# A change to a kernel

A Trainium2 kernel in raw Bass. Each change is traced through the code before it is run; then its result is given, and at the end why.

## The inputs

From the reference program:

~~~python
kernel_name = 'mk_conv_seq_d1_conv_nhwc64_3acdc1'
_drawn_inputs = setup_inputs
def setup_inputs(seed: int = 0):
    np.random.seed(seed)
    _w = jnp.asarray
    def _rec_inputs():
        import jax
        import jax.numpy as jnp
        _gk = jax.random.key(seed)
        x = -0.000125 + 0.9999 * jax.random.normal(jax.random.fold_in(_gk, 1), (8, 128, 512, 64), jnp.float32)
        return x
    x = _rec_inputs()
    def _L0_conv_setup():
        import jax, jax.numpy as jnp
        import numpy as np
        B, C, N, T = (8, 128, 512, 64)
        key = jax.random.key(seed)
        ks = jax.random.split(key, 16)
        s = 0.05
        return {'x': jax.random.normal(ks[0], (B, C, N, T), jnp.float32), 'W_w': jax.random.normal(ks[1], (C, C), jnp.float32) * s, 'W_b': jax.random.normal(ks[2], (C,), jnp.float32) * s, 'conv_w': jax.random.normal(ks[3], (C, C), jnp.float32) * s, 'conv_b': jax.random.normal(ks[4], (C,), jnp.float32) * s, 'theta': jax.random.normal(ks[5], (C, C), jnp.float32) * s, 'memory': jax.random.normal(ks[6], (N, C), jnp.float32) * s, 'a_vec': jax.random.uniform(ks[7], (2 * C, 1), jnp.float32) * s, 'cw': jax.random.normal(ks[8], (N, N), jnp.float32) * s, 'cwa': jax.random.normal(ks[9], (N, N), jnp.float32) * s, 'fc_w': jax.random.normal(ks[10], (1, 2), jnp.float32) * s, 'fc_b': jax.random.normal(ks[11], (1,), jnp.float32) * s, 'emb': jax.random.normal(ks[12], (1, C, N, 1), jnp.float32), 'cheb': jax.random.normal(ks[13], (1, N, N), jnp.float32)}
    _L0_conv_all = _L0_conv_setup()
    _L0_conv_in = {k: v for k, v in _L0_conv_all.items() if k in ('W_w', 'W_b', 'conv_w', 'conv_b', 'theta', 'memory', 'a_vec', 'cw', 'cwa', 'fc_w', 'fc_b', 'emb', 'cheb', )}
    del _L0_conv_all
    return {
        "x": x,
        "L0_conv_W_w": _L0_conv_in["W_w"],
        "L0_conv_W_b": _L0_conv_in["W_b"],
        "L0_conv_conv_w": _L0_conv_in["conv_w"],
        "L0_conv_conv_b": _L0_conv_in["conv_b"],
        "L0_conv_theta": _L0_conv_in["theta"],
        "L0_conv_memory": _L0_conv_in["memory"],
        "L0_conv_a_vec": _L0_conv_in["a_vec"],
        "L0_conv_cw": _L0_conv_in["cw"],
        "L0_conv_cwa": _L0_conv_in["cwa"],
        "L0_conv_fc_w": _L0_conv_in["fc_w"],
        "L0_conv_fc_b": _L0_conv_in["fc_b"],
        "L0_conv_emb": _L0_conv_in["emb"],
        "L0_conv_cheb": _L0_conv_in["cheb"],
    }
def setup_inputs(seed=0):
    import zlib
    import numpy as np
    out = dict(_drawn_inputs(seed))
    spreads = {}
    factors = {'L0_conv_W_w': 7.439,
     'L0_conv_W_b': 4.09,
     'L0_conv_conv_w': 3.678,
     'L0_conv_theta': 3.4,
     'L0_conv_memory': 200.0,
     'L0_conv_a_vec': 8.0,
     'L0_conv_cw': 8.0,
     'L0_conv_cwa': 200.0,
     'L0_conv_fc_w': 200.0,
     'L0_conv_conv_b': 8.0}
    for name, (base, spread) in spreads.items():
        noise = np.random.default_rng([zlib.crc32(name.encode()), seed]).standard_normal(out[name].shape)
        drawn = base * np.exp(spread * noise) if base else spread * noise
        out[name] = jnp.asarray(drawn.astype(out[name].dtype))
    for name, factor in factors.items():
        out[name] = (out[name] * factor).astype(out[name].dtype)
    return out
~~~

## The kernel

This version passes the check below. Parts that the changes do not touch are left out, as marked.

~~~python
from contextlib import ExitStack
import numpy as np
import concourse.bass as bass
from concourse import mybir
F32 = mybir.dt.float32
F32R = mybir.dt.float32r
ALU = mybir.AluOpType
ACT = mybir.ActivationFunctionType
AX = mybir.AxisListType
B, C, N, T = 8, 128, 512, 64
P = 128
NT = N // P
KEEP = int(N * 0.8)
SCALE = float(np.float32(1.0) / np.sqrt(np.float32(C)))
# ... lines 15 to 24 stand in the diff
MAKE = [49, 52, 10, 16]
# ... lines 26 to 37 stand in the diff
        tiles += [(1, i) for i in range(NT) if MAKE_1[i] + offset == u]
    else:
        tiles += [(b + 1, i) for i in (2, 3) if MAKE[i] + offset == u]
    return [(a, i) for a, i in tiles if 0 <= a < B]
def searching(b, u):
    start, spread = (SEARCH_1, SPREAD_1) if b + 1 == 1 else (SEARCH, SPREAD)
    if not 0 <= b + 1 < B:
        return []
    return [(b + 1, i, n) for i in range(NT) for n in range(ROUNDS) if start[i] + n * spread[i] // ROUNDS == u]
# ... lines 47 to 54 stand in the diff
    return [j for j in range(CHUNKS) if 11 * j // 8 + 2 == u]
def build(nc, x, xt, x_time, w_nat, w_t, w_b, theta_t, conv_t, conv_b, mem_t, a_vec, cw, cwa, fc, emb, out):
    with ExitStack() as ctx:
        def sb(name, shape, dt=F32):
            return ctx.enter_context(nc.sbuf_tensor(name, shape, dt))
        def ps(name, shape):
# ... lines 61 to 76 stand in the diff
        cw_sb = sb("cw_sb", [P, NT, N])
        cwa_sb = sb("cwa_sb", [P, NT, N])
        xs = sb("xs", [P, N])
        hT = sb("hT", [P, N])
        e_row = sb("e_row", [P, N])
        emb_sb = sb("emb_sb", [P, N])
        memT_sb = sb("memT_sb", [P, N])
        wT_sb = sb("wT_sb", [P, P])
        w_sb, thT_sb, cvT_sb, mixT = (work[:, WB - 1, 0, k * P:(k + 1) * P] for k in range(4))
# ... lines 86 to 91 stand in the diff
        wb_t = sb("wb_t", [P, 1])
        cb_sb = sb("cb_sb", [P, 1])
        a_sb = sb("a_sb", [P, 2])
        fc_sb = sb("fc_sb", [P, 3])
        low8 = sb("low8", [P, NT, 8])
        sneg = sb("sneg", [P, NT, 2])
        ssum = sb("ssum", [P, NT, 2])
        coef = sb("coef", [P, NT, 2])
        lneg = sb("lneg", [P, NT])
        lsum = sb("lsum", [P, NT])
# ... lines 102 to 110 stand in the diff
        xb_set = sem("xb_set")
        xb_landed = [sem(f"xb_landed{i}") for i in range(XN)]
        staged = [sem(f"staged{i}") for i in range(STAGE)]
        stored = [sem(f"stored{i}") for i in range(OB)]
        xh_ready = sem("xh_ready")
        xl_ready = sem("xl_ready")
        node_done = sem("node_done")
        yh_ready = sem("yh_ready")
        yl_ready = sem("yl_ready")
        mix_done = sem("mix_done")
        scaled_ready = sem("scaled_ready")
        row_done = sem("row_done")
        summed = sem("summed")
        pre = sem("pre")
        pre_sb = sem("pre_sb")
        bias_done = sem("bias_done")
        bias_ready = sem("bias_ready")
        h_ps = sem("h_ps")
        folded = sem("folded")
        h_sb = sem("h_sb")
        wh_ps = sem("wh_ps")
        erow_ready = sem("erow_ready")
        wh1_ready = sem("wh1_ready")
        s_done = sem("s_done")
        relu_done = sem("relu_done")
# ... lines 136 to 142 left out
        lexp_done = sem("lexp_done")
        lrec_ready = sem("lrec_ready")
        prob_ready = sem("prob_ready")
        masked = sem("masked")
        ahi_ready = sem("ahi_ready")
# ... lines 148 to 155 stand in the diff
            return CHUNKS * (r + 1 if r == 0 else r)
# ... lines 157 to 203 stand in the diff
                if g < STEPS:
# ... lines 205 to 211 stand in the diff
        @block.tensor
        def _(pe):
            pe.wait_ge(weights_in, N_WEIGHTS)
            nc.tensor.matmul(ps_adj[:, 0, 0:P], thT_sb[:, :], cvT_sb[:, :], start=True, stop=True).then_inc(pre, 1)
            pe.wait_ge(pre_sb, 1)
# ... lines 217 to 232 stand in the diff
                banks = wh_banks(r)
                nc.tensor.matmul(banks[:, 1, :], a_sb[:, 1:2].to_broadcast([P, P]), hT[:, :], start=True, stop=True)
                for i in range(NT):
                    last = nc.tensor.matmul(banks[:, 0, i:i + 1], hT[:, i * P:(i + 1) * P], a_sb[:, 0:1], start=True, stop=True)
                last.then_inc(wh_ps, 1)
            def scores(a, i):
                if a == 0 and i == 0:
                    pe.wait_ge(h_sb, 1)
                elif i == 0:
                    pe.wait_ge(erow_ready, a + 1)
                    pe.wait_ge(wh1_ready, a + 1)
                else:
                    pe.wait_ge(relu_done, a * NT + i)
                if a > 0 and i == (0 if a == 1 else 2):
                    pe.wait_ge(bias_ready, a)
                h_i = hT[:, i * P:(i + 1) * P]
                nc.tensor.matmul(ps_adj[:, 0, :], h_i, memT_sb[:, :], start=True, stop=True)
# ... lines 250 to 286 stand in the diff
                    nc.tensor.matmul(ps_adj[:, 1, :], pb_split[:, 0, :], lo, start=False, stop=False)
# ... lines 288 to 315 stand in the diff
        @block.scalar
        def _(act):
            act.wait_ge(pre, 1)
            nc.scalar.mul(mixT[:, :], ps_adj[:, 0, 0:P], -1.0).then_inc(pre_sb, 1)
            act.wait_ge(pre, 2)
            nc.scalar.copy(pT[:, :], ps_adj[:, 1, 0:P]).then_inc(pre_sb, 1)
            act.wait_ge(pre_sb, 2)
            nc.scalar.copy(p_split[:, 0, :], pT[:, :]).then_inc(pre_sb, 1)
            nc.scalar.mul(wb_t[:, :], wb_sb[:, :], float(T))
            act.wait_ge(pre, 3)
# ... lines 326 to 340 stand in the diff
            def relu(a, i):
                act.wait_ge(s_done, a * NT + i + 1)
                if i >= WB:
                    act.wait_ge(logit_sum, a * NT + i - WB + 1)
                nc.scalar.activation(work[:, i % WB, :, :].rearrange("p s m -> p (s m)"), ps_adj[:, :, :].rearrange("p s m -> p (s m)"), ACT.Relu, scale=SCALE).then_inc(relu_done, 1)
            def exps(a, i):
                act.wait_ge(sneg_ready, a * NT + i + 1)
                w = work[:, i % WB, :, :]
                nc.scalar.activation(w[:, 0, :], w[:, 0, :], ACT.Exp, bias=sneg[:, i, 0:1], accum_out=ssum[:, i, 0:1])
                nc.scalar.activation(w[:, 1, :], w[:, 1, :], ACT.Exp, bias=sneg[:, i, 1:2], accum_out=ssum[:, i, 1:2]).then_inc(exp_done, 1)
            def scale_second(a, i):
                act.wait_ge(coef_ready, a * NT + i + 1)
                w = work[:, i % WB, 1, :]
                nc.scalar.activation(w, w, ACT.Identity, bias=fc_sb[:, 2:3], scale=coef[:, i, 1:2]).then_inc(second_ready, 1)
            def row_exp(a, i):
                act.wait_ge(lneg_ready, a * NT + i + 1)
                nc.scalar.activation(prob[:, i, :], prob[:, i, :], ACT.Exp, bias=lneg[:, i:i + 1], accum_out=lsum[:, i:i + 1]).then_inc(lexp_done, 1)
            def normalise(a, i):
# ... lines 359 to 364 stand in the diff
                nc.scalar.copy(adj_hi[:, a % 2, i, :], prob[:, i, :]).then_inc(ahi_ready, 1)
            def side(b, u):
                for a, i in making(b, u, 1):
                    relu(a, i)
                for a, i in making(b, u, 3):
                    exps(a, i)
                for a, i in making(b, u, 5):
                    scale_second(a, i)
                for a, i in making(b, u, 9):
                    row_exp(a, i)
                for a, i in making(b, u, 11):
                    normalise(a, i)
                for a, i in masking(b, u, 1):
# ... lines 378 to 387 stand in the diff
                    if g >= XS:
                        act.wait_ge(node_done, g - XS + 1)
# ... lines 390 to 412 stand in the diff
                    side(b, u)
                    split_x(g + 2)
                    side(b, u + 1)
        @block.gpsimd
        def _(pool):
            x_flat = x.rearrange("b q c k n -> (b q) c k n")
# ... lines 419 to 434 stand in the diff
                pool.wait_ge(scaled_ready, g + 1)
                for s in range(2):
# ... lines 437 to 454 stand in the diff
        @block.vector
        def _(dve):
            V = nc.vector
            steps = [0]
            def step(instruction):
                steps[0] += 1
                instruction.then_inc(dve_step, 1)
                return steps[0]
            def after(n):
# ... lines 464 to 473 stand in the diff
            def score_max(a, i):
                dve.wait_ge(relu_done, a * NT + i + 1)
                V.tensor_reduce(sneg[:, i, :], work[:, i % WB, :, :], AX.X, ALU.max, negate=True).then_inc(sneg_ready, 1)
            def coefficients(a, i):
                dve.wait_ge(exp_done, a * NT + i + 1)
                after(step(V.reciprocal(coef[:, i, :], ssum[:, i, :])))
                step(V.tensor_scalar(coef[:, i, 0:1], coef[:, i, 0:1], fc_sb[:, 0:1], None, ALU.mult))
                V.tensor_scalar(coef[:, i, 1:2], coef[:, i, 1:2], fc_sb[:, 1:2], None, ALU.mult).then_inc(coef_ready, 1)
# ... lines 482 to 487 stand in the diff
                step(V.scalar_tensor_tensor(prob[:, i, :], e_row[:, :], wh1[:, i:i + 1], cw_sb[:, i, :], ALU.add, ALU.mult))
            def attention(a, i):
                w0, w1 = work[:, i % WB, 0, :], work[:, i % WB, 1, :]
                dve.wait_ge(second_ready, a * NT + i + 1)
                dve.wait_ge(coef_ready, a * NT + i + 1)
                after(step(V.scalar_tensor_tensor(w0, w0, coef[:, i, 0:1], w1, ALU.mult, ALU.add)))
                V.tensor_tensor(w0, w0, cwa_sb[:, i, :], ALU.mult).then_inc(attn_ready, 1)
            def row_max(a, i):
                dve.wait_ge(logit_sum, a * NT + i + 1)
                V.tensor_reduce(lneg[:, i:i + 1], prob[:, i, :], AX.X, ALU.max, negate=True).then_inc(lneg_ready, 1)
            def row_reciprocal(a, i):
                dve.wait_ge(lexp_done, a * NT + i + 1)
                after(step(V.reciprocal(rec[:, i:i + 1], lsum[:, i:i + 1])))
                V.tensor_scalar(lrec[:, i:i + 1], rec[:, i:i + 1], -1.0, None, ALU.mult).then_inc(lrec_ready, 1)
            replaced = {}
            def smallest(a, i, n):
                if n == 0:
                    dve.wait_ge(prob_ready, a * NT + i + 1)
                    values = prob[:, i, :]
                else:
                    after(replaced[a, i, n - 1])
                    values = rest[:, i, :]
                found = step(V.max(low8[:, i, :], values))
                if n == ROUNDS - 1:
                    after(found)
                    found = step(V.memset(low8[:, i, DROP - 8 * n:8], MARK))
# ... lines 514 to 519 stand in the diff
                after(replaced[a, i, ROUNDS - 1])
                V.scalar_tensor_tensor(prob[:, i, :], rest[:, i, :], MARK, prob[:, i, :], ALU.is_gt, ALU.mult).then_inc(masked, 1)
            def low_adj(a, i):
                dve.wait_ge(ahi_ready, a * NT + i + 1)
# ... lines 524 to 532 stand in the diff
                    mark(a, i, n, step_of_max)
                for a, i in making(b, u, 2):
                    score_max(a, i)
                for a, i in making(b, u, 3):
                    first_term(a, i)
                for a, i in making(b, u, 4):
                    coefficients(a, i)
                for a, i in making(b, u, 6):
                    attention(a, i)
                for a, i in making(b, u, 8):
                    row_max(a, i)
                for a, i in making(b, u, 10):
                    row_reciprocal(a, i)
                for a, i in masking(b, u, 0):
                    apply_mask(a, i)
                for a, i in masking(b, u, 2):
                    low_adj(a, i)
                r = b + 2
                if 1 < r < B:
                    for j in chunks_at(u):
                        add_time(r, j)
                if r < B and u == project_wh_at(r) + 1:
                    take_wh1(r)
            def split_y(g):
# ... lines 557 to 584 stand in the diff
                    side(b, u + 1)
def kernel(**inputs):
    from concourse import bacc
    from concourse.bass_utils import run_bass_kernel_spmd
    v = {k: np.asarray(w) for k, w in inputs.items()}
    x = v["x"][:, :, ::-1, :]
# ... lines 591 to 597 stand in the diff
        ("w_b", v["L0_conv_W_b"].reshape(C, 1)),
        ("theta_t", t(v["L0_conv_theta"])),
        ("conv_t", t(v["L0_conv_conv_w"])),
        ("conv_b", v["L0_conv_conv_b"].reshape(C, 1)),
        ("mem_t", t(v["L0_conv_memory"][::-1])),
        ("a_vec", t(v["L0_conv_a_vec"].reshape(2, C))),
        ("cw", v["L0_conv_cw"][::-1, ::-1]),
        ("cwa", v["L0_conv_cwa"][::-1, ::-1]),
        ("fc", np.concatenate([v["L0_conv_fc_w"].reshape(1, 2), v["L0_conv_fc_b"].reshape(1, 1)], axis=1)),
        ("emb", v["L0_conv_emb"].reshape(C, N)[:, ::-1]),
# ... lines 608 to 610 left out
    for name, w in data:
        w = np.ascontiguousarray(w)
        arrays[name + "_dram"] = w
        args.append(nc.dram_tensor(name + "_dram", w.shape, mybir.dt.from_np(w.dtype), kind="ExternalInput").ap())
    out = nc.dram_tensor("out_dram", (B, T // 2, C, 2, N), F32, kind="ExternalOutput").ap()
# ... lines 616 to 618 left out
    return np.ascontiguousarray(o.transpose(0, 2, 4, 1, 3).reshape(B, C, N, T)[:, :, ::-1, :])
~~~

## The check

Each version is built for the chip and then run in the instruction-level simulator with its race detector on. The run must end, and the outputs must be finite and agree with the reference within bounds. A version can fail by a data race, a semaphore race, a deadlock, NaN or inf, wrong values, a read of memory that it has not written, or a refusal by the build. The simulator fills memory that was never written with NaN and refuses most reads of bytes that still belong to an earlier tile.

## Change 1, to the kernel above

~~~diff
--- before.py
+++ after.py
@@ -15,10 +15,13 @@
 PAIRS = T // 2
 STEPS = B * PAIRS
 UNITS = 2 * PAIRS
+FIRST = PAIRS
 XT, XS, YB, YP, OB, XN, WB = 3, 3, 3, 2, 3, 3, 3
 CN = 16
 CHUNKS = N // CN
 STAGE = 5
+ADDED = 22
+GROUPS = CN * T // P
 DROP = N - KEEP
 ROUNDS = (DROP + 7) // 8
 MARK = -2.0
@@ -26,12 +29,13 @@
 SEARCH = [0, 0, 30, 30]
 SPREAD = [30, 30, 30, 30]
 MASK = [31, 32, 60, 61]
-MAKE_1 = [5, 8, 22, 26]
-SEARCH_1 = [20, 20, 38, 38]
-SPREAD_1 = [18, 18, 20, 20]
-MASK_1 = [38, 39, 59, 60]
+MAKE_1 = [2, 5, 18, 24]
+SEARCH_1 = [16, 16, 39, 39]
+SPREAD_1 = [23, 23, 22, 22]
+MASK_1 = [39, 40, 61, 61]
 PROJECT_H, PROJECT_WH = 45, 47
-PROJECT_WH_0 = 50
+PROJECT_H_1, PROJECT_WH_0 = 48, 50
+MIXED_EARLY = 11
 def making(b, u, offset):
     tiles = [(b + 2, i) for i in (0, 1) if b + 2 != 1 and MAKE[i] + offset == u]
     if b + 1 == 1:
@@ -47,8 +51,24 @@
 def masking(b, u, offset):
     start = MASK_1 if b + 1 == 1 else MASK
     return [(b + 1, i) for i in range(NT) if 0 <= b + 1 < B and start[i] + offset == u]
+def project_h_at(r):
+    return PROJECT_H_1 if r == 1 else PROJECT_H
 def project_wh_at(r):
-    return PROJECT_WH_0 if r == 0 else PROJECT_WH
+    return PROJECT_WH_0 if r in (0, 1) else PROJECT_WH
+def mixing_at(b, u):
+    if b == -2:
+        return [MIXED_EARLY + k for k in range(2) if u == 53 + k]
+    return [j for j in range(MIXED_EARLY + 2, CHUNKS) if b == -1 and u == 2 * (j - MIXED_EARLY - 2)]
+def taking_at(b, u):
+    if b == -2:
+        return [MIXED_EARLY - 1] if u == 47 else []
+    return [j for j in range(MIXED_EARLY, CHUNKS) if b == -1 and u == 2 * (j - MIXED_EARLY)]
+def adding_at(b, u):
+    if b == -2:
+        return {45: [0, 1], 50: [2], 53: [3], 57: [4]}.get(u, [])
+    return [k for k in range(5, ADDED) if b == -1 and u == 2 * (k - 5)]
+def folding_at(b, u):
+    return [k for k in range(ADDED, CHUNKS) if b == -1 and u == 38 + k - ADDED]
 def chunks_at(u):
     return [j for j in range(CHUNKS) if 11 * j // 8 == u]
 def refills_at(u):
@@ -61,16 +81,11 @@
             return ctx.enter_context(nc.psum_tensor(name, shape, F32))
         def sem(name):
             return ctx.enter_context(nc.semaphore(name))
-        xt_in = sb("xt_in", [P, XT, 2, NT, P])
-        xt_hi = sb("xt_hi", [P, XS, 2, NT, P], F32R)
-        xt_lo = sb("xt_lo", [P, XS, 2, NT, P], F32R)
-        y_hi = sb("y_hi", [P, YB, 2, N], F32R)
-        y_lo = sb("y_lo", [P, YB, 2, N], F32R)
+        mixed = nc.dram_tensor("mixed_dram", (N, T, C), F32).ap()
+        xt_in = sb("xt_in", [P, XT, NT, 2, P])
         o_sb = sb("o_sb", [P, OB, 2, N])
         x_nat = sb("x_nat", [P, XN, 2, N])
         stage = sb("stage", [P, STAGE, CN, T])
-        adj_hi = sb("adj_hi", [P, 2, NT, N], F32R)
-        adj_lo = sb("adj_lo", [P, 2, NT, N], F32R)
         prob = sb("prob", [P, NT, N])
         work = sb("work", [P, WB, 2, N])
         rest = sb("rest", [P, NT, N])
@@ -86,6 +101,9 @@
         pT = sb("pT", [P, P])
         p_split = sb("p_split", [P, 2, P], F32R)
         pb_split = sb("pb_split", [P, 2, P], F32R)
+        column_sums = sb("column_sums", [P, N], F32R)
+        pb_rows = sb("pb_rows", [P, P], F32R)
+        parts = sb("parts", [P, P], F32R)
         bias_e = sb("bias_e", [P, 2, N])
         pb_row = sb("pb_row", [P, P])
         wb_sb = sb("wb_sb", [P, 1])
@@ -102,9 +120,27 @@
         lrec = sb("lrec", [P, NT])
         wh1 = sb("wh1", [P, NT])
         rec = sb("rec", [P, NT])
+        EARLY = 2 * 4 + 4 * XS
+        with nc.sbuf_tensor("early", [P, EARLY, 2, N], F32) as early:
+            pass
+        adj_hi = sb("adj_hi", [P, 2, NT, N], F32R)
+        adj_lo = sb("adj_lo", [P, 2, NT, N], F32R)
+        xt_hi = sb("xt_hi", [P, XS, NT, 2, P], F32R)
+        xt_lo = sb("xt_lo", [P, XS, NT, 2, P], F32R)
+        y_hi = sb("y_hi", [P, YB, 2, N], F32R)
+        y_lo = sb("y_lo", [P, YB, 2, N], F32R)
         ps_y = [ps(f"ps_y{i}", [P, 2, N]) for i in range(YP)]
         ps_out = ps("ps_out", [P, 2, N])
         ps_adj = ps("ps_adj", [P, 2, N])
+        first_in = [sem(f"first_in{j}") for j in range(CHUNKS)]
+        first_mixed = sem("first_mixed")
+        sums_high = sem("sums_high")
+        first_taken = sem("first_taken")
+        first_out_a = sem("first_out_a")
+        first_out_b = sem("first_out_b")
+        first_out_c = sem("first_out_c")
+        added_0 = sem("added_0")
+        added_1 = sem("added_1")
         weights_in = sem("weights_in")
         tables_in = sem("tables_in")
         xt_landed = [sem(f"xt_landed{i}") for i in range(XT)]
@@ -148,8 +184,27 @@
         alo_ready = sem("alo_ready")
         dve_step = sem("dve_step")
         N_WEIGHTS, N_TABLES = 16 * 9, 16 * 3
+        homes = [rest[:, 0:2, :], prob[:, 2:4, :], rest[:, 2:4, :]]
+        homes += [early[:, k, :, :] for k in (0, 1, 4, 5, 2, 3, 6, 7)]
+        homes += [early[:, k, :, :] for k in range(8, EARLY)]
+        homes += [o_sb[:, k, :, :] for k in range(OB)]
+        homes += [x_nat[:, k, :, :] for k in range(XN)]
+        homes += [xt_in[:, k, :, :, :].rearrange("p i s c -> p (i s c)").rearrange("p (s n) -> p s n", s=2) for k in range(XT)]
+        HOMES_A, HOMES_B = 3, 4
+        assert len(homes) == CHUNKS
+        def home(j):
+            return homes[j].rearrange("p s n -> p (s n)")
+        def mix_banks(j):
+            return ps_y[0] if j % 2 == 0 else ps_out
+        def first_banks(g):
+            return (ps_y[0], ps_y[1], ps_out)[g % 3]
+        added = bias_e
+        def stage_slot(c):
+            return (c - CHUNKS) % STAGE
+        def stage_count(c):
+            return 16 * ((c - CHUNKS) // STAGE + 1)
         def stage_slots(c):
-            return stage[:, c % STAGE, :, :].rearrange("p n t -> p (n t)").rearrange("p (k n) -> p k n", n=N)
+            return stage[:, stage_slot(c), :, :].rearrange("p n t -> p (n t)").rearrange("p (k n) -> p k n", n=N)
         def wh_banks(r):
             return ps_y[1] if r == 0 else ps_adj
         def sums_done(r):
@@ -157,47 +212,76 @@
         block = ctx.enter_context(nc.Block())
         @block.sync
         def _(sp):
-            xt_flat = xt.rearrange("b q p k i c -> (b q) p k i c")
+            xt_flat = xt.rearrange("b q p i k c -> (b q) p i k c")
+            x_flat = x.rearrange("b q c k n -> (b q) c k n")
             o_flat = out.rearrange("b q c k n -> (b q) c k n")
+            mixed_xt = mixed.rearrange("(i p) (q k) c -> q p i (k c)", p=P, k=2)
+            mixed_chunks = mixed.rearrange("(j n) (u g) c -> j (n u) (g c)", n=CN, g=GROUPS)
+            def load_first(j):
+                sp.dma_start(home(j), x_time[0, :, j * CN:(j + 1) * CN, :].rearrange("c n t -> c (n t)")).then_inc(first_in[j], 16)
+            def store_first(j):
+                sp.wait_ge(first_taken, j + 1)
+                landed = first_out_a if j < HOMES_A else first_out_b if j < HOMES_A + HOMES_B else first_out_c
+                sp.dma_start(mixed_chunks[j], home(j)).then_inc(landed, 16)
             def load_chunk(c):
                 if c >= B * CHUNKS:
                     return
                 before, r, j = c - STAGE, c // CHUNKS, c % CHUNKS
-                if 0 <= before < CHUNKS:
-                    sp.wait_ge(summed, before + 1)
-                elif CHUNKS <= before < 2 * CHUNKS:
-                    sp.wait_ge(folded, before - CHUNKS + 1)
+                if CHUNKS <= before < CHUNKS + ADDED:
+                    sp.wait_ge(added_0, max(1, before - CHUNKS))
+                    sp.wait_ge(added_1, max(1, before - CHUNKS))
+                elif CHUNKS + ADDED <= before < 2 * CHUNKS:
+                    sp.wait_ge(folded, before - CHUNKS - ADDED + 1)
                 elif before >= 2 * CHUNKS:
                     sp.wait_ge(summed, before - CHUNKS + 1)
                 if r == 1:
-                    sp.dma_start(stage_slots(c), x[1, j]).then_inc(staged[c % STAGE], 16)
+                    sp.dma_start(stage_slots(c), x[1, j]).then_inc(staged[stage_slot(c)], 16)
                 else:
-                    sp.dma_start(stage[:, c % STAGE, :, :], x_time[r, :, j * CN:(j + 1) * CN, :]).then_inc(staged[c % STAGE], 16)
+                    sp.dma_start(stage[:, stage_slot(c), :, :], x_time[r, :, j * CN:(j + 1) * CN, :]).then_inc(staged[stage_slot(c)], 16)
             def load_xt(g):
                 if g < STEPS:
                     if g >= XT:
                         sp.wait_ge(xl_ready, 2 * (g - XT + 1))
-                    sp.dma_start(xt_in[:, g % XT, :, :, :], xt_flat[g]).then_inc(xt_landed[g % XT], 16)
+                    if g < FIRST:
+                        sp.dma_start(xt_in[:, g % XT, :, :, :].rearrange("p i k c -> p i (k c)"), mixed_xt[g]).then_inc(xt_landed[g % XT], 16)
+                    else:
+                        sp.dma_start(xt_in[:, g % XT, :, :, :], xt_flat[g - FIRST]).then_inc(xt_landed[g % XT], 16)
+            def load_x(g):
+                if g < FIRST:
+                    if g >= XN:
+                        sp.wait_ge(row_done, 2 * (g - XN + 1))
+                    sp.dma_start(x_nat[:, g % XN, :, :], x_flat[g]).then_inc(xb_landed[g % XN], 16)
             def store(g):
                 sp.wait_ge(row_done, 2 * (g + 1))
                 sp.dma_start(o_flat[g], o_sb[:, g % OB, :, :]).then_inc(stored[g % OB], 16)
-            for c in range(STAGE):
-                load_chunk(c)
+            for j in range(STAGE):
+                load_first(j)
             for dst, src in ((w_sb, w_nat), (wT_sb, w_t), (thT_sb, theta_t), (cvT_sb, conv_t), (memT_sb, mem_t),
                              (wb_sb, w_b), (cb_sb, conv_b), (a_sb, a_vec)):
                 sp.dma_start(dst[:, :], src).then_inc(weights_in, 16)
             sp.dma_start(fc_sb[:, :], fc.to_broadcast([P, 3])).then_inc(weights_in, 16)
-            for c in range(STAGE, CHUNKS + STAGE):
-                load_chunk(c)
-                if c == CHUNKS - 1:
-                    sp.dma_start(emb_sb[:, :], emb).then_inc(tables_in, 16)
-                    for dst, src in ((cw_sb, cw), (cwa_sb, cwa)):
-                        sp.dma_start(dst[:, :, :], src.rearrange("(i p) m -> p i m", p=P)).then_inc(tables_in, 16)
-                    for g in range(XT):
-                        load_xt(g)
-            for u in range(UNITS):
-                for j in refills_at(u):
-                    load_chunk(CHUNKS + j + STAGE)
+            for j in range(STAGE, CHUNKS):
+                load_first(j)
+            sp.dma_start(emb_sb[:, :], emb).then_inc(tables_in, 16)
+            for dst, src in ((cw_sb, cw), (cwa_sb, cwa)):
+                sp.dma_start(dst[:, :, :], src.rearrange("(i p) m -> p i m", p=P)).then_inc(tables_in, 16)
+            for k in range(STAGE):
+                load_chunk(CHUNKS + k)
+            for j in range(CHUNKS):
+                store_first(j)
+                if j >= MIXED_EARLY:
+                    load_chunk(CHUNKS + STAGE + j - MIXED_EARLY)
+            for k in range(CHUNKS - MIXED_EARLY, CHUNKS - STAGE):
+                load_chunk(CHUNKS + STAGE + k)
+            sp.wait_ge(first_out_a, 16 * HOMES_A)
+            sp.wait_ge(first_out_b, 16 * HOMES_B)
+            sp.wait_ge(first_out_c, 16 * (CHUNKS - HOMES_A - HOMES_B))
+            for g in range(XT):
+                load_xt(g)
+            for g in range(XN):
+                load_x(g)
+            for k in range(STAGE):
+                load_chunk(2 * CHUNKS + k)
             load_xt(3)
             for g in range(STEPS + 3):
                 load_xt(g + 4)
@@ -205,7 +289,10 @@
                     for u in (2 * (g % PAIRS), 2 * (g % PAIRS) + 1):
                         for j in refills_at(u):
                             load_chunk((g // PAIRS + 2) * CHUNKS + j + STAGE)
-                if g >= 3:
+                if 0 <= g - 2 < FIRST:
+                    store(g - 2)
+                    load_x(g - 2 + XN)
+                if g - 3 >= FIRST:
                     store(g - 3)
             for k in range(OB):
                 sp.wait_ge(stored[k], 16 * ((STEPS - 1 - k) // OB + 1))
@@ -217,16 +304,31 @@
             nc.tensor.matmul(ps_adj[:, 1, 0:P], w_sb[:, :], mixT[:, :], start=True, stop=True).then_inc(pre, 1)
             pe.wait_ge(pre_sb, 2)
             nc.tensor.matmul(ps_adj[:, 0, 0:P], wb_sb[:, 0:1].to_broadcast([P, P]), mixT[:, :], start=True, stop=True).then_inc(pre, 1)
-            pe.wait_ge(pre_sb, 7)
+            def mix_first(j):
+                pe.wait_ge(first_in[j], 16)
+                if j >= 2:
+                    pe.wait_ge(first_taken, j - 1)
+                columns = home(j).rearrange("p (n g) -> p g n", g=GROUPS)
+                for k in range(GROUPS):
+                    last = nc.tensor.matmul(mix_banks(j)[:, k // 4, (k % 4) * P:(k % 4 + 1) * P], columns[:, k, :], pT[:, :], start=True, stop=True)
+                last.then_inc(first_mixed, 1)
             def project_h(r):
-                pe.wait_ge(summed, sums_done(r))
-                pe.wait_ge(relu_done, r * NT)
-                nc.tensor.matmul(ps_adj[:, 0, :], wT_sb[:, :], xs[:, :], start=True, stop=True).then_inc(h_ps, 1)
+                if r == 1:
+                    pe.wait_ge(added_0, ADDED - 1)
+                    pe.wait_ge(added_1, ADDED - 1)
+                    nc.tensor.matmul(ps_adj[:, 0, :], wT_sb[:, :], added[:, 0, :], start=False, stop=False)
+                    nc.tensor.matmul(ps_adj[:, 0, :], wT_sb[:, :], added[:, 1, :], start=False, stop=True).then_inc(h_ps, 1)
+                else:
+                    pe.wait_ge(summed, sums_done(r))
+                    pe.wait_ge(relu_done, r * NT)
+                    nc.tensor.matmul(ps_adj[:, 0, :], wT_sb[:, :], xs[:, :], start=True, stop=True).then_inc(h_ps, 1)
             def fold_time(j):
                 c = CHUNKS + j
-                pe.wait_ge(staged[c % STAGE], 16 * (c // STAGE + 1))
+                if j == ADDED:
+                    pe.wait_ge(relu_done, NT)
+                pe.wait_ge(staged[stage_slot(c)], stage_count(c))
                 for k in range(2):
-                    last = nc.tensor.matmul(ps_out[:, 0, :], wT_sb[:, :], stage_slots(c)[:, k, :], start=j == 0 and k == 0, stop=j == CHUNKS - 1 and k == 1)
+                    last = nc.tensor.matmul(ps_adj[:, 0, :], wT_sb[:, :], stage_slots(c)[:, k, :], start=j == ADDED and k == 0, stop=False)
                 last.then_inc(folded, 1)
             def project_wh(r):
                 pe.wait_ge(h_sb, r + 1)
@@ -250,37 +352,50 @@
                 nc.tensor.matmul(ps_adj[:, 1, :], h_i, hT[:, :], start=True, stop=True).then_inc(s_done, 1)
             def side(b, u):
                 r = b + 2
+                for j in folding_at(b, u):
+                    fold_time(j)
                 if r < B:
-                    if r == 1:
-                        for j in refills_at(u):
-                            fold_time(j)
-                    elif u == PROJECT_H:
+                    if u == project_h_at(r):
                         project_h(r)
                     if u == project_wh_at(r):
                         project_wh(r)
+                for j in mixing_at(b, u):
+                    mix_first(j)
                 for a, i in making(b, u, 0):
                     scores(a, i)
             def node(g, s):
                 b = g // PAIRS
                 pe.wait_ge(xl_ready, 2 * g + s + 1)
-                if s == 0 and g >= YP:
-                    pe.wait_ge(yl_ready, g - YP + 1)
-                o = ps_y[g % YP][:, s, :]
+                if s == 0 and 3 <= g < FIRST:
+                    pe.wait_ge(scaled_ready, g - 2)
+                elif s == 0 and FIRST <= g < FIRST + YP:
+                    pe.wait_ge(scaled_ready, g - 1)
+                elif s == 0 and g >= FIRST + YP:
+                    pe.wait_ge(yl_ready, g - FIRST - YP + 1)
+                o = first_banks(g)[:, s, :] if g < FIRST else ps_y[g % YP][:, s, :]
                 for i in range(NT):
                     if g % PAIRS == 0 and s == 0:
                         pe.wait_ge(alo_ready, b * NT + i + 1)
                     hi, lo = adj_hi[:, b % 2, i, :], adj_lo[:, b % 2, i, :]
-                    nc.tensor.matmul(o, xt_hi[:, g % XS, s, i, :], hi, start=i == 0, stop=False)
-                    nc.tensor.matmul(o, xt_hi[:, g % XS, s, i, :], lo, start=False, stop=False)
-                    last = nc.tensor.matmul(o, xt_lo[:, g % XS, s, i, :], hi, start=False, stop=i == NT - 1)
+                    nc.tensor.matmul(o, xt_hi[:, g % XS, i, s, :], hi, start=i == 0, stop=False)
+                    nc.tensor.matmul(o, xt_hi[:, g % XS, i, s, :], lo, start=False, stop=False)
+                    last = nc.tensor.matmul(o, xt_lo[:, g % XS, i, s, :], hi, start=False, stop=i == NT - 1 and g >= FIRST)
+                if g < FIRST:
+                    if g == 0 and s == 0:
+                        pe.wait_ge(bias_ready, 1)
+                    last = nc.tensor.matmul(o, pb_rows[0:96, :], column_sums[0:96, :], start=False, stop=True)
                 if s == 1:
                     last.then_inc(node_done, 1)
+            def sum_first():
+                pe.wait_ge(relu_done, NT)
+                pe.wait_ge(erow_ready, 2)
+                for i in range(NT):
+                    pe.wait_ge(alo_ready, i + 1)
+                    nc.tensor.matmul(ps_adj[:, 1, :], parts[:, :], adj_hi[:, 0, i, :], start=i == 0, stop=False)
+                    last = nc.tensor.matmul(ps_adj[:, 1, :], parts[:, :], adj_lo[:, 0, i, :], start=False, stop=i == NT - 1)
+                last.then_inc(bias_done, 1)
             def sum_bias(b):
-                if b == 0:
-                    pe.wait_ge(relu_done, NT)
-                    pe.wait_ge(erow_ready, 2)
-                else:
-                    pe.wait_ge(relu_done, (b + 1) * NT + 2 if b + 1 < B else B * NT)
+                pe.wait_ge(relu_done, (b + 1) * NT + 2 if b + 1 < B else B * NT)
                 for i in range(NT):
                     hi, lo = adj_hi[:, b % 2, i, :], adj_lo[:, b % 2, i, :]
                     nc.tensor.matmul(ps_adj[:, 1, :], pb_split[:, 0, :], hi, start=i == 0, stop=False)
@@ -288,28 +403,32 @@
                     last = nc.tensor.matmul(ps_adj[:, 1, :], pb_split[:, 1, :], hi, start=False, stop=i == NT - 1)
                 last.then_inc(bias_done, 1)
             def channel_mix(g):
-                pe.wait_ge(yl_ready, g + 1)
-                if g >= 1:
-                    pe.wait_ge(scaled_ready, g)
+                pe.wait_ge(yl_ready, g - FIRST + 1)
+                pe.wait_ge(scaled_ready, g)
                 for s in range(2):
                     o = ps_out[:, s, :]
                     nc.tensor.matmul(o, p_split[:, 0, :], y_hi[:, g % YB, s, :], start=True, stop=False)
                     nc.tensor.matmul(o, p_split[:, 1, :], y_hi[:, g % YB, s, :], start=False, stop=False)
                     last = nc.tensor.matmul(o, p_split[:, 0, :], y_lo[:, g % YB, s, :], start=False, stop=True)
                 last.then_inc(mix_done, 1)
+            for j in range(MIXED_EARLY):
+                mix_first(j)
+            pe.wait_ge(pre_sb, 10)
             for u in range(PROJECT_H, UNITS):
                 side(-2, u)
             for u in range(UNITS):
                 side(-1, u)
             for g in range(STEPS + 2):
                 b, u = g // PAIRS, 2 * (g % PAIRS)
+                if g == 0:
+                    sum_first()
                 if g < STEPS:
                     node(g, 0)
                     side(b, u)
                     node(g, 1)
-                    if u == 0:
+                    if u == 0 and b > 0:
                         sum_bias(b)
-                if g >= 2:
+                if g - 2 >= FIRST:
                     channel_mix(g - 2)
                 if g < STEPS:
                     side(b, u + 1)
@@ -326,15 +445,17 @@
             nc.scalar.copy(pb_row[:, :], ps_adj[:, 0, 0:P]).then_inc(pre_sb, 1)
             act.wait_ge(pre_sb, 4)
             nc.scalar.copy(pb_split[:, 0, :], pb_row[:, :]).then_inc(pre_sb, 1)
-            act.wait_ge(pre_sb, 7)
+            nc.scalar.copy(pb_rows[:, :], pb_row[:, :]).then_inc(pre_sb, 1)
+            def take_first(j):
+                act.wait_ge(first_mixed, j + 1)
+                act.wait_ge(summed, j + 1)
+                nc.scalar.copy(home(j), mix_banks(j)[:, :, :].rearrange("p s n -> p (s n)")).then_inc(first_taken, 1)
+            def take_sums():
+                act.wait_ge(bias_done, 1)
+                nc.scalar.copy(column_sums[:, :], ps_adj[:, 1, :]).then_inc(sums_high, 1)
             def take_h(r):
-                if r == 1:
-                    act.wait_ge(folded, CHUNKS)
-                    h = ps_out[:, 0, :]
-                else:
-                    act.wait_ge(h_ps, 1 if r == 0 else r)
-                    h = ps_adj[:, 0, :]
-                nc.scalar.activation(hT[:, :], h, ACT.Identity, bias=wb_t[:, 0:1]).then_inc(h_sb, 1)
+                act.wait_ge(h_ps, r + 1)
+                nc.scalar.activation(hT[:, :], ps_adj[:, 0, :], ACT.Identity, bias=wb_t[:, 0:1]).then_inc(h_sb, 1)
             def take_e(r):
                 act.wait_ge(wh_ps, r + 1)
                 nc.scalar.copy(e_row[:, :], wh_banks(r)[:, 1, :]).then_inc(erow_ready, 1)
@@ -359,6 +480,8 @@
                 act.wait_ge(lrec_ready, a * NT + i + 1)
                 nc.scalar.mul(prob[:, i, :], prob[:, i, :], lrec[:, i:i + 1]).then_inc(prob_ready, 1)
             def high_adj(a, i):
+                if a == 0:
+                    act.wait_ge(first_out_b, 16 * HOMES_B)
                 if a >= 2:
                     act.wait_ge(node_done, PAIRS * (a - 1))
                 act.wait_ge(masked, a * NT + i + 1)
@@ -378,10 +501,12 @@
                     high_adj(a, i)
                 r = b + 2
                 if r < B:
-                    if u == PROJECT_H + 1:
+                    if u == project_h_at(r) + 1:
                         take_h(r)
                     if u == project_wh_at(r) + 1:
                         take_e(r)
+                for j in taking_at(b, u):
+                    take_first(j)
             def split_x(g):
                 if g < STEPS:
                     act.wait_ge(xt_landed[g % XT], 16 * (g // XT + 1))
@@ -390,23 +515,27 @@
                     nc.scalar.copy(xt_hi[:, g % XS, :, :, :], xt_in[:, g % XT, :, :, :]).then_inc(xh_ready, 1)
             def set_bias(g):
                 act.wait_ge(bias_ready, g // PAIRS + 1)
-                if g >= XN:
-                    act.wait_ge(row_done, 2 * (g - XN + 1))
+                act.wait_ge(row_done, 2 * (g - XN + 1))
                 nc.scalar.copy(x_nat[:, g % XN, :, :], bias_e[:, (g // PAIRS) % 2, None, :].to_broadcast([P, 2, N])).then_inc(xb_set, 1)
             def split_y(g):
                 act.wait_ge(node_done, g + 1)
-                if g >= YB:
-                    act.wait_ge(mix_done, g - YB + 1)
+                if g - FIRST >= YB:
+                    act.wait_ge(mix_done, g - FIRST - YB + 1)
                 nc.scalar.copy(y_hi[:, g % YB, :, :], ps_y[g % YP][:, :, :]).then_inc(yh_ready, 1)
+            for j in range(MIXED_EARLY - 1):
+                take_first(j)
+            act.wait_ge(pre_sb, 10)
             for u in range(PROJECT_H, UNITS):
                 side(-2, u)
-            for g in range(2):
-                split_x(g)
             for u in range(UNITS):
                 side(-1, u)
+                if u == 54:
+                    for g in range(2):
+                        split_x(g)
+            take_sums()
             for g in range(STEPS + 1):
                 b, u = g // PAIRS, 2 * (g % PAIRS)
-                if g >= 1:
+                if g - 1 >= FIRST:
                     split_y(g - 1)
                     set_bias(g - 1)
                 if g < STEPS:
@@ -419,16 +548,29 @@
             def add_logits(a, i):
                 pool.wait_ge(attn_ready, a * NT + i + 1)
                 nc.gpsimd.tensor_tensor(prob[:, i, :], prob[:, i, :], work[:, i % WB, 0, :], ALU.add).then_inc(logit_sum, 1)
+            def add_slots(j):
+                pool.wait_ge(staged[stage_slot(CHUNKS + j)], stage_count(CHUNKS + j))
+                slots, ones = stage_slots(CHUNKS + j), stage_slots(CHUNKS)
+                if j == 0:
+                    return
+                if j >= 2:
+                    pool.wait_ge(added_0, j - 1)
+                nc.gpsimd.tensor_tensor(added[:, 0, :], slots[:, 0, :], (ones if j == 1 else added)[:, 0, :], ALU.add).then_inc(added_0, 1)
+                if j >= 2:
+                    pool.wait_ge(added_1, j - 1)
+                nc.gpsimd.tensor_tensor(added[:, 1, :], slots[:, 1, :], (ones if j == 1 else added)[:, 1, :], ALU.add).then_inc(added_1, 1)
             def side(b, u):
+                for j in adding_at(b, u):
+                    add_slots(j)
                 for a, i in making(b, u, 7):
                     add_logits(a, i)
             def split_x(g):
                 if g < STEPS:
                     pool.wait_ge(xh_ready, g + 1)
                     for s in range(2):
-                        nc.gpsimd.tensor_tensor(xt_lo[:, g % XS, s, :, :], xt_in[:, g % XT, s, :, :], xt_hi[:, g % XS, s, :, :], ALU.subtract).then_inc(xl_ready, 1)
+                        nc.gpsimd.tensor_tensor(xt_lo[:, g % XS, :, s, :], xt_in[:, g % XT, :, s, :], xt_hi[:, g % XS, :, s, :], ALU.subtract).then_inc(xl_ready, 1)
             def load_x(g):
-                pool.wait_ge(xb_set, g + 1)
+                pool.wait_ge(xb_set, g - FIRST + 1)
                 nc.gpsimd.dma_start(x_nat[:, g % XN, :, :], x_flat[g], accum_op=ALU.add).then_inc(xb_landed[g % XN], 16)
             def add_skip(g):
                 pool.wait_ge(xb_landed[g % XN], 16 * (g // XN + 1))
@@ -437,18 +579,20 @@
                     nc.gpsimd.tensor_tensor(o_sb[:, g % OB, s, :], o_sb[:, g % OB, s, :], x_nat[:, g % XN, s, :], ALU.add).then_inc(row_done, 1)
             for u in range(PROJECT_H, UNITS):
                 side(-2, u)
+            for u in range(UNITS):
+                side(-1, u)
             for g in range(2):
                 split_x(g)
-            for u in range(UNITS):
-                side(-1, u)
             for g in range(STEPS + 3):
                 b, u = g // PAIRS, 2 * (g % PAIRS)
-                if g >= 3:
+                if 0 <= g - 2 < FIRST:
+                    add_skip(g - 2)
+                if g - 3 >= FIRST:
                     add_skip(g - 3)
                 if g < STEPS:
                     side(b, u)
                     split_x(g + 2)
-                if 1 <= g <= STEPS:
+                if FIRST <= g - 1 < STEPS:
                     load_x(g - 1)
                 if g < STEPS:
                     side(b, u + 1)
@@ -464,10 +608,13 @@
                 dve.wait_ge(dve_step, n)
             def add_time(r, j):
                 c = r * CHUNKS + j
-                dve.wait_ge(staged[c % STAGE], 16 * (c // STAGE + 1))
-                if j == 0 and r > 1:
-                    dve.wait_ge(h_ps, r - 1)
-                V.tensor_reduce(xs[:, j * CN:(j + 1) * CN], stage[:, c % STAGE, :, :], AX.X, ALU.add).then_inc(summed, 1)
+                dve.wait_ge(staged[stage_slot(c)], stage_count(c))
+                if j == 0:
+                    dve.wait_ge(h_ps, 1 if r == 2 else r)
+                V.tensor_reduce(xs[:, j * CN:(j + 1) * CN], stage[:, stage_slot(c), :, :], AX.X, ALU.add).then_inc(summed, 1)
+            def add_first(j):
+                dve.wait_ge(first_in[j], 16)
+                V.tensor_reduce(xs[:, j * CN:(j + 1) * CN], home(j).rearrange("p (n t) -> p n t", t=T), AX.X, ALU.add).then_inc(summed, 1)
             def take_wh1(r):
                 dve.wait_ge(wh_ps, r + 1)
                 V.tensor_copy(wh1[:, :], wh_banks(r)[:, 0, 0:NT]).then_inc(wh1_ready, 1)
@@ -482,6 +629,8 @@
             def first_term(a, i):
                 if a > 0:
                     dve.wait_ge(alo_ready, (a - 1) * NT + i + 1)
+                elif i == 2:
+                    dve.wait_ge(first_out_a, 16 * HOMES_A)
                 if i == 0:
                     dve.wait_ge(erow_ready, a + 1)
                     dve.wait_ge(wh1_ready, a + 1)
@@ -514,6 +663,8 @@
                 return found
             def mark(a, i, n, found):
                 after(found)
+                if a == 0 and n == 0:
+                    dve.wait_ge(first_out_a, 16 * HOMES_A)
                 values = prob[:, i, :] if n == 0 else rest[:, i, :]
                 replaced[a, i, n] = step(V.match_replace(rest[:, i, :], low8[:, i, :], values, MARK))
             def apply_mask(a, i):
@@ -524,9 +675,17 @@
                 V.tensor_tensor(adj_lo[:, a % 2, i, :], prob[:, i, :], adj_hi[:, a % 2, i, :], ALU.subtract).then_inc(alo_ready, 1)
             def make_bias(b):
                 dve.wait_ge(bias_done, b + 1)
-                if b >= 2:
-                    dve.wait_ge(xb_set, PAIRS * (b - 1))
+                if b >= 3:
+                    dve.wait_ge(xb_set, PAIRS * (b - 2))
                 V.scalar_tensor_tensor(bias_e[:, b % 2, :], ps_adj[:, 1, :], cb_sb[:, 0:1], emb_sb[:, :], ALU.add, ALU.mult).then_inc(bias_ready, 1)
+            def low_sums():
+                dve.wait_ge(sums_high, 1)
+                V.tensor_tensor(column_sums[32:64, :], ps_adj[32:64, 1, :], column_sums[32:64, :], ALU.subtract).then_inc(bias_ready, 1)
+            def scale_first(g):
+                dve.wait_ge(node_done, g + 1)
+                if g >= OB:
+                    dve.wait_ge(stored[g % OB], 16 * (g // OB))
+                V.scalar_tensor_tensor(o_sb[:, g % OB, :, :], first_banks(g)[:, :, :], cb_sb[:, 0:1], emb_sb[:, None, :].to_broadcast([P, 2, N]), ALU.add, ALU.mult).then_inc(scaled_ready, 1)
             def side(b, u):
                 found = [(a, i, n, smallest(a, i, n)) for a, i, n in searching(b, u)]
                 for a, i, n, step_of_max in found:
@@ -557,28 +716,34 @@
                 dve.wait_ge(yh_ready, g + 1)
                 V.tensor_tensor(y_lo[:, g % YB, :, :], ps_y[g % YP][:, :, :], y_hi[:, g % YB, :, :], ALU.subtract).then_inc(yl_ready, 1)
             def scale_out(g):
-                dve.wait_ge(mix_done, g + 1)
-                if g >= OB:
-                    dve.wait_ge(stored[g % OB], 16 * (g // OB))
+                dve.wait_ge(mix_done, g - FIRST + 1)
+                dve.wait_ge(stored[g % OB], 16 * (g // OB))
                 V.tensor_tensor(o_sb[:, g % OB, :, :], ps_out[:, :, :], emb_sb[:, None, :].to_broadcast([P, 2, N]), ALU.mult).then_inc(scaled_ready, 1)
-            for j in range(CHUNKS):
-                add_time(0, j)
-            dve.wait_ge(pre_sb, 5)
+            for j in range(MIXED_EARLY):
+                add_first(j)
+            dve.wait_ge(pre_sb, 6)
             V.tensor_tensor(p_split[:, 1, :], pT[:, :], p_split[:, 0, :], ALU.subtract).then_inc(pre_sb, 1)
             V.tensor_tensor(pb_split[:, 1, :], pb_row[:, :], pb_split[:, 0, :], ALU.subtract).then_inc(pre_sb, 1)
+            V.tensor_tensor(pb_rows[64:96, :], pb_row[64:96, :], pb_rows[64:96, :], ALU.subtract).then_inc(pre_sb, 1)
+            V.tensor_scalar(parts[:, :], pb_row[:, :], 0.0, 1.0 / 32, ALU.mult, ALU.add).then_inc(pre_sb, 1)
+            for j in range(MIXED_EARLY, CHUNKS):
+                add_first(j)
             for u in range(PROJECT_H, UNITS):
                 if u == MAKE[0] + 3:
                     dve.wait_ge(tables_in, N_TABLES)
                 side(-2, u)
             for u in range(UNITS):
                 side(-1, u)
+            low_sums()
             for g in range(STEPS + 3):
                 b, u = g // PAIRS, 2 * (g % PAIRS)
-                if g >= 3:
+                if 0 <= g - 1 < FIRST:
+                    scale_first(g - 1)
+                if g - 3 >= FIRST:
                     scale_out(g - 3)
-                if 1 <= g <= STEPS:
+                if FIRST <= g - 1 < STEPS:
                     split_y(g - 1)
-                if g < STEPS and u == 2:
+                if FIRST <= g < STEPS and u == 2:
                     make_bias(b)
                 if g < STEPS:
                     side(b, u)
@@ -591,7 +756,7 @@
     t = lambda m: np.ascontiguousarray(m.T)
     data = [
         ("x", x.transpose(0, 3, 1, 2).reshape(B, T // 2, 2, C, N).transpose(0, 1, 3, 2, 4)),
-        ("xt", x.transpose(0, 3, 2, 1).reshape(B, T // 2, 2, NT, P, C).transpose(0, 1, 4, 2, 3, 5)),
+        ("xt", x[1:].transpose(0, 3, 2, 1).reshape(B - 1, T // 2, 2, NT, P, C).transpose(0, 1, 4, 3, 2, 5)),
         ("x_time", x),
         ("w_nat", v["L0_conv_W_w"]),
         ("w_t", t(v["L0_conv_W_w"])),
~~~

### Trace

1. Hunks in order.
 - Constants: FIRST=32, ADDED=22, GROUPS=8, new MAKE_1, SEARCH_1, SPREAD_1, MASK_1, and helper schedules.
 - Allocations: DRAM `mixed`, `column_sums`, `pb_rows`, `parts`; `early` is opened and closed before adj/xt/y are allocated; new semaphores; homes; stage slots.
 - SP: `load_first`, `store_first`, `load_chunk`, `load_xt`, `load_x`.
 - PE: `mix_first`, `project_h(1)`, `fold_time` into `ps_adj`, `node` on three bank pairs, `sum_first`, `channel_mix` from g=32.
 - ACT: `take_first`, `take_sums`, `take_h`; `split_y` and `set_bias` only from g=32.
 - Pool: `add_slots`, moved `split_x`, `load_x` count rebased.
 - DVE: `add_first`, `low_sums`, `scale_first`, `scale_out`; `split_y` called only from g=32.

2. Space and overlays. `early` is 20 slots of 4096 B. Then adj_hi takes slots 0-3, adj_lo 4-7, xt_hi 8-10, xt_lo 11-13, y_hi 14-16, y_lo 17-19, which is 20 in total. The homes number 3+8+12+9 = 32 = CHUNKS. The rest of SBUF sums to about 124,000 B, plus 81,920 B, so about 206,000 B against about 208 KiB. It fits. PSUM holds 4+2+2 = 8 banks.

3. Are the homes reused too early? j=0..2 live in rest and prob[2:4]; `mark` at n=0 and `first_term` at i=2 wait `first_out_a` 48. adj slot 0 lies on early 0,1,4,5, which are j=3..6, and `high_adj` for a=0 waits `first_out_b` 64. xt_hi, xt_lo, o_sb and x_nat are reached only after SP has waited `first_out_c` 400 and the `xt_landed` chain. adj slot 1 is written by ACT after its `split_x(0)`, behind the same chain.

4. The chunk layout. `columns[:, k, :]` takes elements nn*8+k, with nn = n*8+t//8. The output lands at partition nn, column k*128+c. `mixed_chunks` has partition (n u) and free (g c), the same order. `mix_first(j)` waits `first_taken` j-1, so the pair ps_y[0]/ps_out used by j-2 is free. `take_first` waits both `first_mixed` and `summed`, so both readers of the home are done.

5. Do the start-up waits close a cycle? pre_sb: ACT makes 6, DVE waits 6 and adds 4, total 10. DVE does that after 11 `add_first`, which depend only on loads. PE mixes 11 and 12 at b=-2, u=53 and 54; mix 12 needs `first_taken` 11, given at ACT u=47. Mix 13 at b=-1, u=0 needs 12, given by ACT's take of 11 in the same unit, which needs only mix 11. Mix 31 at u=36 needs 30, which is take 29 at u=36. No cycle.

6. Stage. Chunk c=37 reuses slot 0 after added_0 and added_1 reach 1, which is the j=1 add that reads `ones`. Chunk c=57 has before=52 and waits 20. The counts end at 21 = ADDED-1, what `project_h(1)` waits for. Chunk c=59 has before=54 and waits folded 1; c=68 waits folded 10, the total of folds 22..31. `add_time(2,0)` waits h_ps 1, the last reader of xs. These counts agree.

7. Accumulation of h(1). Folds at u=38..47 start with start=True on `ps_adj[:, 0, :]`; relu of a=0 is done at u=17 and `fold_time` waits `relu_done` 4. Nothing else writes that bank before u=48, so the start=False matmuls add.

8. First bias. `parts` = 1/32, so each group of 32 rows gives pb*colsum: rows 0-31 hi*hi, 32-63 hi*lo, 64-95 lo*hi. `low_sums` writes rows 32:64 after `sums_high` and raises bias_ready to 1, which both `node(0,0)` and `scores(1,0)` wait for. All SBUF inputs of that DVE op, and of the pb_rows one, start in one quadrant, as the Trainium skill's VectorE page asks.

9. Steps g<32. `node(3)` waits scaled_ready 1, which is `scale_first(0)` on the same ps_y[0]. `node(32)` waits 31, covering g=30 on ps_y[0]; `node(33)` waits 32, covering g=31. SP's `load_x` waits row_done 2*(g-2), and xb_landed goes up by 16 per slot visit. Rounds for a=1: starts 16+21=37 before mask 39, and 39+20=59 before mask 61; low_adj falls on u=63. Consistent.

10. The crossover at g=32: every semaphore raised only from here on needs rebasing. xb_set: Pool waits g-FIRST+1, rebased. mix_done: DVE waits g-FIRST+1, ACT waits g-FIRST-YB+1, rebased. yl_ready: PE waits g-FIRST-YP+1 and g-FIRST+1, rebased. What of yh_ready? Its increment is ACT's `nc.scalar.copy(y_hi[:, g % YB, :, :], ps_y[g % YP][:, :, :]).then_inc(yh_ready, 1)`, called under `if g - 1 >= FIRST:`. The first call is `split_y(32)`, giving the value 1. DVE's `split_y` still holds `dve.wait_ge(yh_ready, g + 1)`, an unchanged context line, so `split_y(32)` waits for 33.

11. Can yh_ready reach 33 while DVE stands there? It would need ACT's `split_y(64)`. Meanwhile yl_ready stays 0. PE runs `node(32)` and `node(33)`. `node(34, 0)` has g >= FIRST+YP and waits `yl_ready` 1, which only the stalled DVE instruction raises. node_done stops at 34, so ACT could do at most split_y(32) and split_y(33), yh_ready at most 2. ACT itself stops sooner: `set_bias(32)` waits bias_ready 2, which comes from `make_bias(1)`, behind the DVE wait at g=33. No other printed line increments yh_ready. DVE waits for ACT, ACT for DVE, PE for DVE: a closed cycle.

12. Remaining places. `make_bias(3)` waits xb_set 32, the 32 reads of b=1, correct. `sum_bias(1)` waits relu_done 10, given at b=0, u=53. Output stores for g<32 complete before the stall.

13. Weighing. The overlays, chunk mixing and first batch close on their waits; addressing `early` after its release is the one access resting on builder behaviour, and its bytes are ordered by the first_out waits. The yh_ready count is wrong on every schedule, at the first step of batch 1. The forecast is that the first batch runs and all engines then stop near g=32 to 34.

Verdict before the run: it deadlocks (chance of passing: 3 in 100).

### Result

The version deadlocked.

~~~text
DeadlockException: Deadlock detected!
simulate(): machine quiescent with 54 timeline(s) still parked — deadlock:
  core 0 I-11519: parked on SemWait { wait: SyncWait { sync_type: semaphore, id: 169, ant_name: Some("bias_ready"), wait_mode: sem_ge_imm, wait_value: Some(2), wait_reg: None }, receive_overhead_ns: 4 }
  core 0 I-14220: parked on SemWait { wait: SyncWait { sync_type: semaphore, id: 157, ant_name: Some("xh_ready"), wait_mode: sem_ge_imm, wait_value: Some(36), wait_reg: None }, receive_overhead_ns: 35 }
  core 0 I-17193: parked on SemWait { wait: SyncWait { sync_type: semaphore, id: 160, ant_name: Some("yh_ready"), wait_mode: sem_ge_imm, wait_value: Some(33), wait_reg: None }, receive_overhead_ns: 7 }
[cut]
~~~

## Trying a fix

Steps 10 and 11 found this: I-17193 waits for `yh_ready` 33, I-11519 for `bias_ready` 2 behind it, and I-14220 for `xh_ready` 36 from the stalled ACT. The message is cut after these three. The wait in DVE's `split_y` needs the count rebased by `FIRST`.

~~~diff
--- before.py
+++ after.py
@@ -714,5 +714,5 @@
                     take_wh1(r)
             def split_y(g):
-                dve.wait_ge(yh_ready, g + 1)
+                dve.wait_ge(yh_ready, g - FIRST + 1)
                 V.tensor_tensor(y_lo[:, g % YB, :, :], ps_y[g % YP][:, :, :], y_hi[:, g % YB, :, :], ALU.subtract).then_inc(yl_ready, 1)
             def scale_out(g):
~~~

`split_y(32)` now waits for 1, which ACT raises before `set_bias(32)`. DVE then raises `yl_ready` 1 and reaches `make_bias(1)`, so `node(34, 0)` and `set_bias(32)` are released. At the last step g = 255, 224 increments match the wait. The neighbouring waits on `mix_done`, `xb_set` and `scaled_ready` recount correctly. The risk is a later race or wrong value in batches 1 to 7, which the stall hid; none shows in the printed lines. Chance of passing: 88 in 100.

The patched version stopped with an error in the simulator.

~~~text
RuntimeError: Attempt to update semaphore #148 xb_landed2 in software dma but it must start at 0 and instead its value is 160
~~~

### A second try, on top of the first

The first fault is gone: Pool's first `load_x` stands behind `xb_set` 1, which the stall kept from coming. A second fault now shows. SP's new `load_x` raises `xb_landed[g % XN]` for g = 0 to 31, and slot 2 has ten of those loads (2, 5 to 29), 16 * 10 = 160. Pool's `load_x(32)` is a software DMA on slot 32 % 3 = 2, and its semaphore has to start at 0. Slots 0 and 1 would stand at 16 * 11 = 176 for `load_x(33)` and `load_x(34)`. SP's `load_x` set this off. The two queues need separate semaphores, and Pool's count has to start afresh at `FIRST`. The Trainium skill's DMA page asks for a dedicated semaphore that is 0 at first DMA use. No other printed semaphore serves both queues.

~~~diff
--- before.py
+++ after.py
@@ -135,4 +135,5 @@
         first_in = [sem(f"first_in{j}") for j in range(CHUNKS)]
         first_mixed = sem("first_mixed")
+        x_landed = [sem(f"x_landed{i}") for i in range(XN)]
         sums_high = sem("sums_high")
         first_taken = sem("first_taken")
@@ -251,5 +252,5 @@
                     if g >= XN:
                         sp.wait_ge(row_done, 2 * (g - XN + 1))
-                    sp.dma_start(x_nat[:, g % XN, :, :], x_flat[g]).then_inc(xb_landed[g % XN], 16)
+                    sp.dma_start(x_nat[:, g % XN, :, :], x_flat[g]).then_inc(x_landed[g % XN], 16)
             def store(g):
                 sp.wait_ge(row_done, 2 * (g + 1))
@@ -574,5 +575,8 @@
                 nc.gpsimd.dma_start(x_nat[:, g % XN, :, :], x_flat[g], accum_op=ALU.add).then_inc(xb_landed[g % XN], 16)
             def add_skip(g):
-                pool.wait_ge(xb_landed[g % XN], 16 * (g // XN + 1))
+                if g < FIRST:
+                    pool.wait_ge(x_landed[g % XN], 16 * (g // XN + 1))
+                else:
+                    pool.wait_ge(xb_landed[g % XN], 16 * ((g - FIRST) // XN + 1))
                 pool.wait_ge(scaled_ready, g + 1)
                 for s in range(2):
~~~

SP now raises only `x_landed`, so all three `xb_landed` semaphores are 0 at Pool's first use. Steps 32, 33 and 34 wait for 16 and step 35 for 32, one increment per slot visit. Reuse of `x_nat` across the crossover stays ordered by `row_done` and `xb_set`. Three more semaphores are needed; the ids in the messages leave room. Later batches remain unrun, so a further hidden fault is the main risk. Chance of passing: 88 in 100.

The patched version passed the check.

The patched version passes the simulator's check; it was not run on a chip. The first run tested the `yh_ready` hunk alone; the `x_landed` and `xb_landed` hunks ran only together. Both faults are cured; nothing of the change is given up and no order is added. The first try spoke only of a later race or wrong value. It did not name the fault that the printed lines already showed, SP's `load_x` raising `xb_landed`. "SP now raises only `x_landed`" holds only between those two.

## Why change 1 failed

The deciding rule for the stall comes from the code: a wait cannot pass when every remaining increment stands behind it. Before the change, ACT and DVE both counted `yh_ready` from g = 0, so `g + 1` matched. A chip would be harmed too: the Trainium skill's page on debugging hangs lists unsatisfiable semaphore waits as a cause of hangs.

The second fault has another rule, the one the simulator enforces and the skill's DMA page gives: a software DMA's semaphore is dedicated and stands at 0 at first use. The count alone did not break it. In the failing version `add_skip(32)` would wait for 16 * 11, which ten SP loads and one Pool load would supply. What breaks it is SP raising a semaphore that a software DMA takes over. Before the change Pool's `load_x` alone raised `xb_landed`, from g = 0, and that protected it.

The trace in hindsight. The forecast before the run was right. Steps 10 and 11 decided it and hold. Step 12's claim that the stores for g < 32 complete agrees with the printed waits: at step 33 SP needs `xl_ready` 70, `summed` 66 and `row_done` 64 to reach `store(31)`, and all three are given. Step 5 says that ACT's take of 11 "needs only mix 11", which is false: `take_first(11)` also waits for `summed` 12. DVE's `add_first(11)` gives it after the wait for `pre_sb` 6 and the load of chunk 11, so this closes no cycle. The start-up waits of step 5 do not hang, because the run got to step 33. The patched version's pass also speaks, in the simulator, for the values of the first batch and the accumulation of step 7. The trace named no second fault: step 9 counted 16 per slot visit on `xb_landed` but did not ask which queues raise it, and the stall hid the answer until Pool's first load.

To carry over. When a stage of a pipeline is made to start at a later step, recount every semaphore raised only inside that stage and compare each wait on it, unchanged lines included, at the first step that still runs. Where another queue takes over the earlier steps, give its DMAs a semaphore of their own.
